# A change to a kernel

A Trainium2 kernel in Tile. Each change is traced through the code before it is run; then its result is given, and at the end why.

## The inputs

From the reference program:

~~~python
kernel_name = 'mk_conv_preact_d2_conv_nchw512_769f76'
~~~

The reference program's inputs, by name, type and shape:

~~~text
x: float32 [2, 512, 64, 64]
L0_conv_dw_w: float32 [512, 1, 3, 3]
L0_conv_dw_b: float32 [512]
L0_conv_ln_g: float32 [512]
L0_conv_ln_b: float32 [512]
L0_conv_off_w: float32 [512, 288]
L0_conv_off_b: float32 [288]
L0_conv_mask_w: float32 [512, 144]
L0_conv_mask_b: float32 [144]
L0_conv_in_w: float32 [512, 512]
L0_conv_in_b: float32 [512]
L0_conv_out_w: float32 [512, 512]
L0_conv_out_b: float32 [512]
L1_conv_Wq: float32 [64, 512]
L1_conv_Wk: float32 [64, 512]
L1_conv_Wv: float32 [512, 512]
L1_conv_align_w: float32 [64]
L1_conv_Wfc: float32 [512, 512]
L1_conv_bfc: float32 [512]
L1_conv_gamma: float32 [512]
L1_conv_beta: float32 [512]
~~~

## The kernel

This version passes the check below. Parts that the changes do not touch are left out, as marked.

~~~python
from collections import deque
from contextlib import ExitStack
import concourse.bass as bass
import concourse.tile as tile
from concourse import mybir
from concourse.masks import make_identity
from concourse._compat import with_exitstack
F32 = mybir.dt.float32
I32 = mybir.dt.int32
AF = mybir.ActivationFunctionType
ALU = mybir.AluOpType
AX = mybir.AxisListType
PSUM = bass.MemoryType.PSUM
DRAM = bass.MemoryType.DRAM
P = 128
NB = 2
C = 512
KB = C // P
H = W = 64
S = H * W
WP = W + 2
NPOS = WP * WP
XPL = 4420
G = 16
CG = C // G
NP = 9
GP = G * NP
CH = 512
NCH = S // CH
ROWS = CH // W
NT = S // P
NQ = NPOS // P
QLAST = NQ * P
CORNERS = (0, 1, WP, WP + 1)
DQ = 64
RND = 12582912.0
EPS = 1e-5
@with_exitstack
def general_path(ctx: ExitStack, tc: tile.TileContext, t_in: dict, out: bass.AP):
# ... lines 40 to 42 left out
    const = ctx.enter_context(tc.tile_pool(name="const", bufs=1))
    dram = ctx.enter_context(tc.tile_pool(name="dram", bufs=1, space=DRAM))
    tables = [dram.tile([NPOS * G, 4 * CG], F32, name=f"table{n}") for n in range(NB)]
    x1_d = [dram.tile([NCH, P, KB, CH], F32, name=f"x1_{n}") for n in range(NB)]
    c0_d = dram.tile([NCH, P, KB, CH], F32, name="c0")
    def load(name, shape, src=None, pool=const):
        t = pool.tile(shape, F32, name=f"{name}_sb")
        nc.sync.dma_start(t, t_in[name] if src is None else src)
        return t
    def load_w(name, cols, pool):
        return load(name, [P, KB, cols], t_in[name].rearrange("(kb p) m -> p kb m", p=P), pool)
    gmat = load("gmat", [P, P])
    ident = const.tile([P, P], F32, name="ident")
    make_identity(nc, ident)
    eps = const.tile([P, 1], F32, name="eps")
    nc.vector.memset(eps, EPS)
    stats2 = [const.tile([P, KB, NCH, 6], F32, name=f"stats2_{n}") for n in range(NB)]
    def group_norm(mv, k, small, psum):
        p1 = psum.tile([P, CH], F32, tag="st", name="gn_p1")
        nc.tensor.matmul(p1[:, : 2 * k], gmat, mv.rearrange("p k s -> p (k s)"), start=True, stop=True)
        gm = small.tile([P, k, 2], F32, name=f"gn_gm{k}")
        nc.vector.tensor_copy(gm.rearrange("p k s -> p (k s)"), p1[:, : 2 * k])
        d = small.tile([P, k], F32, name=f"gn_d{k}")
        nc.vector.tensor_sub(d, mv[:, :, 0], gm[:, :, 0])
        nc.vector.tensor_mul(d, d, d)
        p2 = psum.tile([P, CH], F32, tag="st", name="gn_p2")
        nc.tensor.matmul(p2[:, :k], gmat, d, start=True, stop=True)
        var = small.tile([P, k], F32, name=f"gn_var{k}")
        nc.vector.tensor_add(var, gm[:, :, 1], p2[:, :k])
        nc.scalar.activation(var, var, AF.Sqrt, bias=eps)
        sc = small.tile([P, k], F32, name=f"gn_sc{k}")
        nc.vector.reciprocal(sc, var)
        bi = small.tile([P, k], F32, name=f"gn_bi{k}")
        nc.vector.scalar_tensor_tensor(bi, gm[:, :, 0], -1.0, sc, ALU.mult, ALU.mult)
        return sc, bi
    with ExitStack() as l0:
        wp = l0.enter_context(tc.tile_pool(name="l0w", bufs=1))
        big = l0.enter_context(tc.tile_pool(name="l0big", bufs=4))
        cv = l0.enter_context(tc.tile_pool(name="l0conv", bufs=2))
        gp = l0.enter_context(tc.tile_pool(name="l0gather", bufs=4))
        sm = l0.enter_context(tc.tile_pool(name="l0small", bufs=2))
        ps = l0.enter_context(tc.tile_pool(name="l0ps", bufs=2, space=PSUM))
        xp = wp.tile([P, KB, XPL], F32, name="xp")
        for kb in range(KB):
# ... lines 87 to 104 left out
        ones = wp.tile([P, P], F32, name="ones_c")
        nc.vector.memset(ones, 1.0 / C)
        def build_table(n):
            for kb in range(KB):
                raw = []
                st = sm.tile([P, 8, 6], F32, name="gn_st")
                for h in range(2):
                    t = big.tile([P, S // 2], F32, tag="big", name="xraw")
# ... lines 113 to 116 left out
                mv = sm.tile([P, 1, 2], F32, name="gn_mv")
# ... lines 118 to 128 left out
            if QLAST < NPOS:
                z = sm.tile([(NPOS - QLAST) * G, 4 * CG], F32, name="zeros")
                nc.vector.memset(z, 0.0)
                nc.sync.dma_start(rows[QLAST * G :, :], z)
            for k in range(NQ):
                quad = big.tile([P, G, 4, CG], F32, tag="big", name="quad")
                for j, d in enumerate(CORNERS):
                    pq = ps.tile([P, C], F32, tag="mm", bufs=4, name="pq")
# ... lines 137 to 152 left out
        def features(n, ch):
            a = cv.tile([P, KB, CH], F32, tag="conv", name="conv")
            for kb in range(KB):
                acc = a[:, kb, :].rearrange("p (r c) -> p r c", c=W)
                img = xp[:, kb, :NPOS].rearrange("p (r c) -> p r c", c=WP)
                for tap in range(9):
                    r0 = ch * ROWS + tap // 3
                    src = img[:, r0 : r0 + ROWS, tap % 3 : tap % 3 + W]
                    wt = dw_w[:, kb, tap : tap + 1]
                    if tap == 0:
                        nc.vector.tensor_scalar(acc, src, wt, dw_b[:, kb : kb + 1], ALU.mult, ALU.add)
                    else:
                        nc.vector.scalar_tensor_tensor(acc, src, wt, acc, ALU.mult, ALU.add)
                yield
            def mean_over_c(src):
                p = ps.tile([P, CH], F32, tag="st", name="p_mean")
                for kb in range(KB):
                    nc.tensor.matmul(p, ones, src[:, kb, :], start=(kb == 0), stop=(kb == KB - 1))
                return p
            mu = mean_over_c(a)
            nc.vector.tensor_sub(a, a, mu.unsqueeze(1).to_broadcast([P, KB, CH]))
            f = cv.tile([P, KB, CH], F32, tag="feat", name="feat")
            nc.scalar.activation(f, a, AF.Square)
            yield
            var = mean_over_c(f)
            rstd = sm.tile([P, CH], F32, name="rstd", bufs=1)
            nc.scalar.activation(rstd, var, AF.Sqrt, bias=eps)
            nc.vector.reciprocal(rstd, rstd)
            yield
            nc.vector.tensor_mul(a, a, rstd.unsqueeze(1).to_broadcast([P, KB, CH]))
            for kb in range(KB):
                nc.scalar.activation(
                    f[:, kb, :], a[:, kb, :], AF.Gelu,
                    bias=ln_b[:, kb : kb + 1], scale=ln_g[:, kb : kb + 1],
                )
            feats[n, ch] = f
            yield
        points = {}
        def sampling(n, t):
            f = feats[n, t // 4]
            cols = slice((t % 4) * P, (t % 4 + 1) * P)
            po = ps.tile([P, C], F32, tag="mm", bufs=4, name="po")
# ... lines 195 to 198 left out
            xy = sm.tile([P, 2 * GP], F32, name="xy")
# ... lines 200 to 203 left out
            m = sm.tile([P, G, NP], F32, name="m")
# ... lines 205 to 207 left out
            r = sm.tile([P, 2 * GP], F32, name="r")
# ... lines 209 to 211 left out
            pos = sm.tile([P, GP], F32, name="pos", bufs=1)
            nc.vector.scalar_tensor_tensor(pos, r[:, GP:], float(WP), r[:, :GP], ALU.mult, ALU.add)
            idx = sm.tile([P, GP], I32, name="idx")
            nc.vector.scalar_tensor_tensor(idx, pos, float(G), gidx, ALU.mult, ALU.add)
            yield
            sx = sm.tile([P, G], F32, name="sx")
# ... lines 218 to 224 left out
            wt = sm.tile([P, GP, 4], F32, name="wt")
            lo = sm.tile([P, GP], F32, name="lo", bufs=1)
            hi = sm.tile([P, GP], F32, name="hi", bufs=1)
# ... lines 228 to 236 left out
        def step(queue):
            while queue:
                try:
                    next(queue[0])
                    return
                except StopIteration:
                    queue.popleft()
        def drain(queue):
            while queue:
                step(queue)
# ... lines 247 to 250 left out
        for n in range(NB):
            for t in range(NT):
                ch, sub = divmod(t, 4)
                if sub == 0:
                    res = big.tile([P, KB, CH], F32, tag="big", name="res")
                    nc.sync.dma_start(res, x_v[n, :, :, ch * CH : (ch + 1) * CH])
                    dT = big.tile([P, KB, CH], F32, tag="big", name="dT")
# ... lines 258 to 265 left out
                acc = sm.tile([P, G, CG], F32, name="acc")
                for g in range(G):
                    v = gp.tile([P, NP, 4 * CG], F32, name="v")
# ... lines 269 to 282 left out
                pt = ps.tile([P, KB, P], F32, tag="tr", name="p_tr")
# ... lines 284 to 286 left out
                if sub == 3:
                    for cb in range(KB):
                        py = ps.tile([P, C], F32, tag="mm", bufs=4, name="py")
# ... lines 290 to 304 left out
    with ExitStack() as l1:
        xc = l1.enter_context(tc.tile_pool(name="xc", bufs=10))
        bnp = l1.enter_context(tc.tile_pool(name="bnp", bufs=1))
        gamma = load("L1_conv_gamma", [P, KB], None, bnp)
        beta = load("L1_conv_beta", [P, KB], None, bnp)
        bst = bnp.tile([P, KB, NB * NCH, 6], F32, name="bst")
        last = []
        with ExitStack() as at:
            aw = at.enter_context(tc.tile_pool(name="l1w", bufs=1))
            kv = at.enter_context(tc.tile_pool(name="l1kv", bufs=1))
            wk2 = at.enter_context(tc.tile_pool(name="l1work", bufs=2))
            ps = at.enter_context(tc.tile_pool(name="l1ps", bufs=2, space=PSUM))
# ... lines 317 to 321 left out
            ones = aw.tile([P, P], F32, name="ones_k")
            nc.vector.memset(ones, 1.0)
            nmz = aw.tile([P, 4, DQ + 1], F32, name="nmz")
            nc.vector.memset(nmz, 0.0)
            wv = xc.tile([P, KB, C], F32, tag="xc", name="wv")
            nc.sync.dma_start(wv, t_in["L1_conv_Wv"].rearrange("(kb p) m -> p kb m", p=P))
            wc = aw.tile([P, KB, C], F32, name="wc")
            for cb in range(KB):
                pw = ps.tile([P, C], F32, tag="mm", name="pw")
# ... lines 331 to 336 left out
            for n in range(NB):
                mv = wk2.tile([P, KB, 2], F32, name="mv2")
# ... lines 339 to 341 left out
                kT = kv.tile([DQ + 1, S], F32, name="kT")
                nc.vector.memset(kT[DQ : DQ + 1, :], 1.0)
                vt = kv.tile([P, S // P, C], F32, name="vt")
                xs = []
                for ch in range(NCH):
                    xt = xc.tile([P, KB, CH], F32, tag="xc", name="xt")
# ... lines 348 to 354 left out
                    pk = ps.tile([P, CH], F32, tag="mm", name="pk")
# ... lines 356 to 360 left out
                    for sub in range(4):
                        pv = ps.tile([P, C], F32, tag="av", bufs=4, name="pv")
# ... lines 363 to 368 left out
                def queries(qb):
                    pq = ps.tile([P, CH], F32, tag="mm", name="pq")
# ... lines 371 to 374 left out
                    q = wk2.tile([DQ + 1, CH], F32, name="q")
                    nc.scalar.activation(q[:DQ, :], pq[:DQ, :], AF.Tanh)
                    nc.vector.tensor_scalar(q[:DQ, :], q[:DQ, :], al, None, ALU.mult)
                    mx = wk2.tile([P, 4, NCH], F32, name="mx")
                    for qi in range(4):
                        for j in range(NCH):
                            pm = ps.tile([P, CH], F32, tag="mm", name="pm")
# ... lines 382 to 387 left out
                    pn = ps.tile([P, CH], F32, tag="mm", name="pn")
# ... lines 389 to 393 left out
                for qb in range(NCH):
                    qn = queries(qb + 1) if qb + 1 < NCH else None
                    av = [ps.tile([P, CH], F32, tag="av", bufs=4, name=f"av{cb}") for cb in range(KB)]
                    tot = wk2.tile([P, CH], F32, name="tot", bufs=1)
                    def probs(kt):
                        pS = ps.tile([P, CH], F32, tag="st", name="pS")
                        nc.tensor.matmul(pS, kT[:, kt * P : (kt + 1) * P], q, start=True, stop=True)
                        e = wk2.tile([P, CH], F32, name="e", bufs=3)
                        nc.scalar.activation(e, pS, AF.Exp)
                        if kt == 0:
                            nc.vector.tensor_copy(tot, e)
                        else:
                            nc.vector.tensor_add(tot, tot, e)
                        return e
# ... lines 408 to 416 left out
                    pr = ps.tile([P, CH], F32, tag="mm", name="pr")
                    nc.tensor.matmul(pr, ones, tot, start=True, stop=True)
                    rin = wk2.tile([P, CH], F32, name="rin", bufs=1)
                    nc.vector.reciprocal(rin, pr)
                    ct = xc.tile([P, KB, CH], F32, tag="xc", name="ct")
                    for cb in range(KB):
                        nc.vector.tensor_mul(ct[:, cb, :], av[cb], rin)
                        pf = ps.tile([P, CH], F32, tag="mm", name="pf")
# ... lines 425 to 438 left out
        fin = l1.enter_context(tc.tile_pool(name="fin", bufs=4))
        bmv = bnp.tile([P, KB, 2], F32, name="bmv")
        for kb in range(KB):
            nc.vector.bn_aggr(bmv[:, kb, :], bst[:, kb, :, :].rearrange("p a b -> p (a b)"))
        bsc = bnp.tile([P, KB], F32, name="bsc")
# ... lines 444 to 446 left out
        bsh = bnp.tile([P, KB], F32, name="bsh")
        nc.vector.tensor_mul(bsh, bmv[:, :, 0], bsc)
        nc.vector.tensor_sub(bsh, beta, bsh)
        for n in reversed(range(NB)):
            for ch in range(NCH):
                xr = fin.tile([P, KB, CH], F32, name="xr")
                nc.sync.dma_start(xr, x1_d[n][ch])
                if n + 1 < NB:
                    ct = fin.tile([P, KB, CH], F32, name="cr")
# ... lines 456 to 465 left out
WIN = W + 4
PR, PC = 4, 8
SY, SX = PR + 4, PC + 4
SN = SY * SX
PX = W // PC
SEL0 = (PR - 1) * SX + PC - 1
NW = 25
NSEQ = NB * NCH
SUM_MAX = 1e20
SCORE_MAX = 40.0
@with_exitstack
def kernel_body(ctx: ExitStack, tc: tile.TileContext, t_in: dict, out: bass.AP):
    nc = tc.nc
    keep = ctx.enter_context(tc.tile_pool(name="keep", bufs=1))
    far = keep.tile([P, NSEQ], F32, name="far")
    sums = keep.tile([P, 2, 4 * G], F32, name="sums")
    nc.vector.memset(sums, 0.0)
    al = keep.tile([DQ, 2], F32, name="al_f")
# ... lines 484 to 487 left out
    with tc.tile_pool(name="flag", bufs=1) as fp, tc.tile_pool(name="flagps", bufs=1, space=PSUM) as fps:
        ident = fp.tile([P, P], F32, name="ident_f")
        make_identity(nc, ident)
        om1 = fp.tile([P, 1], F32, name="om1")
        nc.vector.tensor_reduce(om1, far, AX.X, ALU.max)
        nc.vector.tensor_scalar(om1, om1, 0.0, 2.0, ALU.is_gt, ALU.mult)
        sm1 = fp.tile([P, 1], F32, name="sm1")
# ... lines 495 to 497 left out
        pt = fps.tile([1, P], F32, name="pt_f")
        nc.tensor.transpose(pt, om1, ident)
        om2 = fp.tile([1, 1], F32, name="om2")
        nc.vector.tensor_reduce(om2, pt, AX.X, ALU.max)
        pa = fps.tile([1, 1], F32, name="pa_f")
        nc.tensor.matmul(pa, al[:, 1:2], al[:, 0:1], start=True, stop=True)
        nc.vector.tensor_max(om2, om2, pa)
        beyond = keep.tile([1, 1], I32, name="beyond")
# ... lines 506 to 511 left out
def window_path(ctx: ExitStack, tc: tile.TileContext, t_in: dict, out: bass.AP, far: bass.AP, sums: bass.AP):
# ... lines 513 to 515 left out
    const = ctx.enter_context(tc.tile_pool(name="wconst", bufs=1))
    dram = ctx.enter_context(tc.tile_pool(name="wdram", bufs=1, space=DRAM))
    x1_d = [dram.tile([NCH, P, KB, CH], F32, name=f"wx1_{n}") for n in range(NB)]
    c0_d = dram.tile([NCH, P, KB, CH], F32, name="wc0")
    wc_d = dram.tile([P, KB, C], F32, name="wvfc")
    v_d = [[dram.tile([P, 7, C // 2], F32, name=f"wv{n}_{k}") for k in range(S // P // 2)] for n in range(NB)]
    def load(name, shape, src=None, pool=const, **kw):
        t = pool.tile(shape, F32, name=f"{name}_sb", **kw)
        nc.sync.dma_start(t, t_in[name] if src is None else src)
        return t
    def load_w(name, cols, pool, **kw):
        return load(name, [P, KB, cols], t_in[name].rearrange("(kb p) m -> p kb m", p=P), pool, **kw)
    gmat = load("gmat", [P, P])
    ident = const.tile([P, P], F32, name="ident")
    make_identity(nc, ident)
    eps = const.tile([P, 1], F32, name="eps")
    nc.vector.memset(eps, EPS)
    stats2 = [const.tile([P, KB, NCH, 6], F32, name=f"stats2_{n}") for n in range(NB)]
    norm0 = []
    early = const.tile([P, 2, CH], F32, name="early")
    wkq = early.rearrange("p a q -> p (a q)")[:, : KB * 3 * DQ].rearrange("p (kb k d) -> p kb k d", kb=KB, k=3)
    al = const.tile([P, 1], F32, name="al2")
    def group_norm_steps(mv, k, small, psum, result):
        p1 = psum.tile([P, CH], F32, tag="mm", name="gn_p1")
        nc.tensor.matmul(p1[:, : 2 * k], gmat, mv.rearrange("p k s -> p (k s)"), start=True, stop=True)
        yield
        gm = small.tile([P, k, 2], F32, name=f"gn_gm{k}")
        nc.vector.tensor_copy(gm.rearrange("p k s -> p (k s)"), p1[:, : 2 * k])
        d = small.tile([P, k], F32, name=f"gn_d{k}")
# ... lines 545 to 547 left out
        p2 = psum.tile([P, CH], F32, tag="mm", name="gn_p2")
        nc.tensor.matmul(p2[:, :k], gmat, d, start=True, stop=True)
        yield
        var = small.tile([P, k], F32, name=f"gn_var{k}")
# ... lines 552 to 554 left out
        sc = small.tile([P, k], F32, name=f"gn_sc{k}")
        nc.vector.reciprocal(sc, var)
        bi = small.tile([P, k], F32, name=f"gn_bi{k}")
        nc.vector.scalar_tensor_tensor(bi, gm[:, :, 0], -1.0, sc, ALU.mult, ALU.mult)
        result += [sc, bi]
    def group_norm(mv, k, small, psum):
        result = []
        for _ in group_norm_steps(mv, k, small, psum, result):
            pass
        return result
    with ExitStack() as l0:
        wp = l0.enter_context(tc.tile_pool(name="w0w", bufs=1))
        io = l0.enter_context(tc.tile_pool(name="w0io", bufs=1))
        cv = l0.enter_context(tc.tile_pool(name="w0conv", bufs=1))
        sm = l0.enter_context(tc.tile_pool(name="w0small", bufs=1))
        ps = l0.enter_context(tc.tile_pool(name="w0ps", bufs=4, space=PSUM))
        xt_d = [dram.tile([WIN, WIN, C], F32, name=f"xt_{n}") for n in range(NB)]
        xn = wp.tile([P, KB, ROWS + 2, W], F32, name="xn")
        in_w = wp.tile([P, KB, C], F32, name="in_w")
        bt = wp.tile([P, G, 2 * PX, PR * PC], F32, name="bt")
        awT = wp.tile([P, G, P], F32, name="awT")
        img = [bt.rearrange("p g q d -> p (g q d)")[:, h * S : (h + 1) * S] for h in range(2)]
        img += [
            io.tile([P, PX, C], F32, tag="patch", name=f"img{h}", bufs=2).rearrange("p q c -> p (q c)") for h in range(2)
        ]
        for kb in range(KB):
            for h in range(2):
                eng = nc.sync if h else nc.scalar
                eng.dma_start(img[kb][:, h * (S // 2) : (h + 1) * (S // 2)], x_v[0, :, kb, h * (S // 2) : (h + 1) * (S // 2)])
        nc.sync.dma_start(in_w, t_in["L0_conv_in_w"].rearrange("(kb p) m -> p kb m", p=P))
        in_b = load("L0_conv_in_b", [P, KB], t_in["L0_conv_in_b"].rearrange("(kb p) -> p kb", p=P), wp)
        dw_w = load("L0_conv_dw_w", [P, KB, 9], None, wp)
        dw_b = load("L0_conv_dw_b", [P, KB], None, wp)
        ln_g = load("L0_conv_ln_g", [P, KB], None, wp)
        ln_b = load("L0_conv_ln_b", [P, KB], None, wp)
        om_w = wp.tile([P, KB, 3, NP, G], F32, name="om_w_pg")
        om_b = wp.tile([P, 3, NP, G], F32, name="om_b_pg")
        om_w0 = cv.tile([P, KB, 3 * GP], F32, tag="feat", name="om_w_sb")
        nc.sync.dma_start(om_w0, t_in["om_w"].rearrange("(kb p) m -> p kb m", p=P))
        om_b0 = cv.tile([P, 3 * GP], F32, tag="dT", name="om_b_sb", bufs=2)
        nc.sync.dma_start(om_b0, t_in["om_b"].partition_broadcast(P))
        for kb in range(KB):
            nc.gpsimd.tensor_copy(om_w[:, kb], om_w0[:, kb].rearrange("p (a g k) -> p a k g", a=3, k=NP))
# ... lines 598 to 600 left out
        ones = wp.tile([P, P], F32, name="ones_c")
        nc.vector.memset(ones, 1.0 / C)
        id32 = wp.tile([P, 32], F32, name="id32")
# ... lines 604 to 606 left out
        sel = wp.tile([P, SEL0 + SN], F32, name="sel")
# ... lines 608 to 612 left out
        edge = io.tile([P, C], F32, tag="res", name="edge", bufs=4)
        nc.sync.dma_start(edge, t_in["L0_conv_in_b"].partition_broadcast(P))
        nc.vector.tensor_scalar(edge, edge, -1.0, None, ALU.mult)
        for n in range(NB):
            for e in (0, 1, WIN - 2, WIN - 1):
                nc.sync.dma_start(xt_d[n][e], edge[:WIN, :])
                nc.sync.dma_start(xt_d[n][2 : H + 2, e, :], edge[:H, :])
        gn = {}
        def image_stats(n):
            mv = sm.tile([P, KB, 2], F32, name="gn_mv")
            room = [early[:, 0], early[:, 1], io.tile([P, CH], F32, name="xraw")] if n else []
            pieces, ahead = deque((kb, h) for kb in range(KB) for h in range(NCH)), deque()
            for kb in range(KB):
                st = sm.tile([P, NCH, 6], F32, name="gn_st")
                for h in range(NCH):
                    if n == 0:
                        t = img[kb][:, h * CH : (h + 1) * CH]
                    else:
                        while len(ahead) < 3 and pieces:
                            k2, h2 = pieces.popleft()
                            ahead.append(room[len(pieces) % 3])
                            nc.scalar.dma_start(ahead[-1], x_v[n, :, k2, h2 * CH : (h2 + 1) * CH])
                        t = ahead.popleft()
                    nc.vector.bn_stats(st[:, h, :], t)
                    yield
                nc.vector.bn_aggr(mv[:, kb, :], st.rearrange("p a b -> p (a b)"))
            yield
            result = []
            yield from group_norm_steps(mv, KB, sm, ps, result)
            sc, bi = result
            gn[n] = [sm.tile([P, KB], F32, name=f"gn_{k}{n}") for k in ("scale", "bias")]
            nc.vector.tensor_copy(gn[n][0], sc)
            nc.vector.tensor_copy(gn[n][1], bi)
        def project(i):
            n, ch = divmod(i, NCH)
            sc, bi = gn[n]
            lo, hi = max(ch * ROWS - 1, 0), min(ch * ROWS + ROWS + 1, H)
            r0 = lo - (ch * ROWS - 1)
            raws = deque()
            def read(kb):
                if i == 0:
                    raws.append(img[kb][:, lo * W : hi * W].rearrange("p (r c) -> p r c", c=W))
                else:
                    t = io.tile([P, ROWS + 2, W], F32, name="raw", bufs=3)
                    nc.sync.dma_start(t[:, : hi - lo, :].rearrange("p r c -> p (r c)"), x_v[n, :, kb, lo * W : hi * W])
                    raws.append(t[:, : hi - lo, :])
            for kb in range(3):
                read(kb)
            yield
            if ch == 0:
                nc.gpsimd.memset(xn[:, :, 0, :], 0.0)
            if ch == NCH - 1:
                nc.gpsimd.memset(xn[:, :, ROWS + 1, :], 0.0)
            for kb in range(KB):
                nc.scalar.activation(
                    xn[:, kb, r0 : r0 + hi - lo, :], raws.popleft(),
                    AF.Identity, bias=bi[:, kb : kb + 1], scale=sc[:, kb : kb + 1],
                )
                if kb + 3 < KB:
                    read(kb + 3)
                yield
            for t in range(ROWS // 2):
                pq = ps.tile([P, C], F32, tag="mm", name="pq")
                for kb in range(KB):
                    nc.tensor.matmul(
                        pq, xn[:, kb, 1 + 2 * t : 3 + 2 * t, :].rearrange("p r c -> p (r c)"), in_w[:, kb, :],
                        start=(kb == 0), stop=(kb == KB - 1),
                    )
                yield
                xj = io.tile([P, C], F32, name="xj", bufs=2)
                nc.scalar.copy(xj, pq)
                for r in range(2):
                    nc.sync.dma_start(xt_d[n][2 + ch * ROWS + 2 * t + r, 2 : W + 2, :], xj[r * W : (r + 1) * W, :])
                yield
        feats = {}
        def features(i):
            a = cv.tile([P, KB, CH], F32, tag="conv", name="conv")
            def tap_of(kb, tap):
                dy, dx = tap // 3, tap % 3 - 1
                acc = a[:, kb, :].rearrange("p (r c) -> p r c", c=W)
                src = xn[:, kb, dy : dy + ROWS, max(dx, 0) : W + min(dx, 0)]
                return acc[:, :, max(-dx, 0) : W + min(-dx, 0)], src, dw_w[:, kb, tap : tap + 1]
            for kb in range(KB):
                dst, src, wt = tap_of(kb, 1)
                nc.scalar.activation(dst, src, AF.Identity, bias=dw_b[:, kb : kb + 1], scale=wt)
            yield
            for kb in range(KB):
                for tap in (0, 2, 3, 4, 5, 6, 7, 8):
                    dst, src, wt = tap_of(kb, tap)
                    nc.vector.scalar_tensor_tensor(dst, src, wt, dst, ALU.mult, ALU.add)
                    if tap < 8:
                        yield
                if kb == 1:
                    tot = sm.tile([P, CH], F32, tag="tot", name="tot")
                    nc.gpsimd.tensor_add(tot, a[:, 0, :], a[:, 1, :])
                elif kb > 1:
                    nc.gpsimd.tensor_add(tot, tot, a[:, kb, :])
                yield
            def mean_over_c(tot):
                p = ps.tile([P, CH], F32, tag="mm", name="p_mean")
                nc.tensor.matmul(p, ones, tot, start=True, stop=True)
                return p
            mu = mean_over_c(tot)
            yield
            nc.vector.tensor_sub(a, a, mu.unsqueeze(1).to_broadcast([P, KB, CH]))
            f = cv.tile([P, KB, CH], F32, tag="feat", name="feat")
            for kb in range(KB):
                nc.scalar.activation(f[:, kb, :], a[:, kb, :], AF.Square)
                if kb == 1:
                    sq = sm.tile([P, CH], F32, tag="tot", name="sq")
                    nc.gpsimd.tensor_add(sq, f[:, 0, :], f[:, 1, :])
                elif kb > 1:
                    nc.gpsimd.tensor_add(sq, sq, f[:, kb, :])
            yield
            var = mean_over_c(sq)
            rstd = sm.tile([P, CH], F32, tag="tot", name="rstd")
            nc.scalar.activation(rstd, var, AF.Sqrt, bias=eps)
            yield
            nc.vector.reciprocal(rstd, rstd)
            nc.vector.tensor_mul(a, a, rstd.unsqueeze(1).to_broadcast([P, KB, CH]))
            yield
            for kb in range(KB):
                nc.scalar.activation(
                    f[:, kb, :].rearrange("p (c q) -> p c q", c=PC), a[:, kb, :].rearrange("p (q c) -> p c q", c=PC),
                    AF.Gelu, bias=ln_b[:, kb : kb + 1], scale=ln_g[:, kb : kb + 1],
                )
                if kb % 2:
                    feats[i] = f
                    yield
        def weights(i):
            f = feats.pop(i)
            o = sm.tile([P, 3, NP, 4 * G], F32, name="o")
            aw = sm.tile([P, 5, 5, 4 * G], F32, name="aw")
            nc.gpsimd.memset(aw.rearrange("p y x q -> p (y x q)"), 0.0)
            for t in range(4):
                po = ps.tile([P, CH], F32, tag="mm", name="po")
# ... lines 749 to 762 left out
            tx = sm.tile([P, 2, 3, NP, 4 * G], F32, tag="tx", name="tx")
# ... lines 764 to 772 left out
            sx = sm.tile([P, 4 * G], F32, name="sx")
            nc.vector.tensor_reduce(sx, m.rearrange("p k q -> p q k"), AX.X, ALU.add)
            rs = sm.tile([P, 4 * G], F32, name="rs")
# ... lines 776 to 780 left out
            my = sm.tile([P, 3, NP, 4 * G], F32, name="my")
# ... lines 782 to 785 left out
            for k in (4, 0, 1, 2, 3, 5, 6, 7, 8):
                kx, ky = divmod(k, 3)
                dst = aw[:, ky : ky + 3, kx : kx + 3, :]
                pk = dst if k == 4 else sm.tile([P, 3, 3, 4 * G], F32, tag="pk", name="pk")
# ... lines 790 to 796 left out
            at = sm.tile([P, G, 4, 32], F32, tag="tx", name="at")
# ... lines 798 to 801 left out
            for b in range(4):
                pt = ps.tile([P, 4, P], F32, tag="mm", name="p_tr")
# ... lines 804 to 808 left out
        def fetch(i, s):
            if i >= NSEQ:
                return
            n, ch = divmod(i, NCH)
            t = io.tile([P, PX, C], F32, name="patch", bufs=2)
            for p in range(PX):
                nc.sync.dma_start(
                    t[:SN, p, :], xt_d[n][ch * ROWS + PR * s : ch * ROWS + PR * s + SY, PC * p : PC * p + SX, :]
                )
            patches[i, s] = t
        def sample(i):
            n, ch = divmod(i, NCH)
            at = [awT[32 * t : 32 * t + NW].rearrange("w g (c s r p) -> w c r g s p", c=2, s=2, r=PR) for t in range(4)]
            for d0 in range(0, PR * PC, 4):
                pb = ps.tile([P, 4, 2 * PX * G], F32, tag="big", bufs=2, name="pb")
# ... lines 824 to 833 left out
            def read(cb):
                res[cb] = io.tile([P, CH], F32, name="res", bufs=4)
                nc.sync.dma_start(res[cb], x_v[n, :, cb, ch * CH : (ch + 1) * CH])
            dT = cv.tile([P, KB, CH], F32, tag="dT", name="dT", bufs=2)
            for s in range(2):
                xp = patches.pop((i, s))
                for cb in range(KB):
                    pa = ps.tile([P, PX, 4, PR * PC], F32, tag="big", bufs=2, name="pa")
# ... lines 842 to 858 left out
            for cb in range(KB):
                py = ps.tile([P, CH], F32, tag="mm", name="py")
# ... lines 861 to 869 left out
                yield
        def run(*generators):
            for gen in generators:
                for _ in gen:
                    pass
        class Chain:
            def __init__(self, stage, i):
                self.steps = stage(i) if 0 <= i < NSEQ else iter(())
            def __call__(self, steps=1):
                for _ in range(steps):
                    next(self.steps, None)
            def rest(self):
                for _ in self.steps:
                    pass
        def period(y, v, m, w, f, g, p, more):
            p()
            y()
            v(4)
            more()
            f(4)
            more()
            y()
            for taps in (9, 7, 6, 6):
                m(2)
                w()
                f(taps)
                w()
                if taps in (7, 9):
                    more()
            w()
            m()
            w()
            m()
            f()
            y()
            f()
            m()
            p()
            w(2)
            y(2)
            w()
            m()
            p()
            f()
            w(2)
            p()
            y(2)
            more()
            f()
            y()
            m()
            p()
            for k, steps in enumerate((1, 2, 2, 2)):
                p()
                w(steps)
                if k == 0:
                    f()
                p()
                if k == 2:
                    more()
                if k < 3:
                    m()
                if k == 0:
                    f()
                if k == 2:
                    g()
            w()
        def next_to_last(y, v, m, w):
            y()
            w(8)
            v(4)
            for steps, tiles in ((1, 2), (1, 2), (2, 2), (1, 1)):
                m(2)
                w(steps)
                y(tiles)
            for _ in range(4):
                m(2)
                w(2)
            w(2)
        def image_norm(n):
            mv = const.tile([P, KB, 2], F32, name=f"mv2_{n}")
            for k in range(KB):
                nc.vector.bn_aggr(mv[:, k, :], stats2[n][:, k, :, :].rearrange("p a b -> p (a b)"))
            yield
            yield from group_norm_steps(mv, KB, const, ps, norm0)
        def last_period(y, v, m, _):
# ... lines 956 to 958 left out
            for steps in (2, 2, 2, 1):
                m(2)
                y(steps)
                next(norm, None)
            for _ in range(8):
                m()
                next(norm, None)
            for _ in norm:
                pass
        def value_weights():
            wv, wf = [cv.tile([P, KB, C], F32, tag="dT", name=name, bufs=2) for name in ("wv", "wf")]
            nc.sync.dma_start(wv, t_in["L1_conv_Wv"].rearrange("(kb p) m -> p kb m", p=P))
            nc.sync.dma_start(wf, t_in["wfcT"].rearrange("(kb p) m -> p kb m", p=P))
            for cb in range(KB):
                pw = ps.tile([P, C], F32, tag="mm", name="pw")
                for kb in range(KB):
                    nc.tensor.matmul(
                        pw, wv[:, kb, cb * P : (cb + 1) * P], wf[:, kb, :], start=(kb == 0), stop=(kb == KB - 1)
                    )
                t = io.tile([P, C], F32, tag="res", name="wc_part", bufs=4)
                nc.scalar.copy(t, pw)
                nc.sync.dma_start(wc_d[:, cb, :], t)
                yield
        def output_bias():
            pb = ps.tile([P, C], F32, tag="mm", name="p_bias")
            for cb in range(KB):
                for kb in range(KB):
                    nc.tensor.matmul(
                        pb[:, cb : cb + 1], out_w[:, kb, cb * P : (cb + 1) * P], in_b[:, kb : kb + 1],
                        start=(kb == 0), stop=(kb == KB - 1),
                    )
            nc.vector.tensor_add(out_b, out_b, pb[:, :KB])
            yield
        run(image_stats(0), project(0), value_weights(), features(0), project(1))
        v = Chain(weights, 0)
        v(23)
        run(features(1), project(2), output_bias())
        fetch(0, 0)
        fetch(0, 1)
        later, y, f = image_stats(1), Chain(sample, NSEQ), Chain(features, 2)
        with tc.manual_schedule():
            f()
            for i in range(NSEQ):
                if i == NCH - 3:
                    run(later)
                    for k, name in enumerate(("wkT", "wqT", "wkT")):
                        nc.sync.dma_start(wkq[:, :, k, :], t_in[name].rearrange("(kb p) m -> p kb m", p=P))
                    for h in range(2):
                        nc.sync.dma_start(al[h * DQ : (h + 1) * DQ, :], t_in["L1_conv_align_w"])
                w, m, g = Chain(weights, i + 1), Chain(sample, i), Chain(features, i + 3)
                if i + 2 >= NSEQ:
                    (next_to_last if i + 1 < NSEQ else last_period)(y, v, m, w)
                    y, v = m, w
                    continue
                period(y, v, m, w, f, g, Chain(project, i + 3), lambda: next(later, None))
                y, v, f = m, w, g
            y.rest()
    with ExitStack() as l1, tc.manual_schedule():
        cp = l1.enter_context(tc.tile_pool(name="w1c", bufs=NCH, reuse_waits="tile"))
        bnp = l1.enter_context(tc.tile_pool(name="w1bnp", bufs=1))
        bst = bnp.tile([P, KB, NB * NCH, 6], F32, name="bst")
        last, res = [], []
        HC = C // 2
        HQ = CH // 2
        NPAIR = S // P // 2
        with ExitStack() as at, ExitStack() as inner:
            aw = at.enter_context(tc.tile_pool(name="w1w", bufs=1))
            wk = at.enter_context(tc.tile_pool(name="w1work", bufs=2))
            iw = l1.enter_context(tc.tile_pool(name="w1in", bufs=1, side="right", reuse_waits="tile"))
            vw = inner.enter_context(tc.tile_pool(name="w1v", bufs=3, side="right"))
            vv = inner.enter_context(tc.tile_pool(name="w1vv", bufs=3, side="right"))
            ps = at.enter_context(tc.tile_pool(name="w1ps", bufs=1, space=PSUM))
            def bank(i, name):
                return ps.tile([P, CH], F32, tag=f"A{i}", name=name)
            class Bank:
                def tile(self, shape, dtype, tag, name):
                    return ps.tile(shape, dtype, tag="A5", name=name)
            pixels = {}
            ones = iw.tile([P, P], F32, name="ones_k")
            nc.vector.memset(ones, 1.0)
            def chunk(n, ch, queue):
                t = cp.tile([P, KB, CH], F32, tag="c", name="xt")
                queue.dma_start(t, x1_d[n][ch])
                return t
            def load_pixels(n, i):
                pair = [chunk(n, 2 * i + h, nc.scalar if n or i == 0 else nc.sync) for h in range(2)]
                return pair, [cp.tile([P, 2, 2, CH], F32, tag="c", name=name) for name in ("xsa", "xsb")]
            def sum_pixels(engine, pair, sums):
                (a1, a2), (sa, sb) = [x.rearrange("p (j r) q -> p j r q", j=2) for x in pair], sums
                engine.tensor_add(sa[:, 0], a2[:, 0], a2[:, 1])
                engine.tensor_sub(sa[:, 1], sa[:, 0], a1[:, 0])
                engine.tensor_sub(sb[:, 0], a1[:, 0], a2[:, 0])
                engine.tensor_sub(sb[:, 1], a1[:, 1], sa[:, 1])
            def value_output():
                t = wk.tile([P, KB, C], F32, tag="x", name="wc", bufs=1)
                nc.sync.dma_start(t, wc_d)
                return t
            def sum_value_output(wc):
                t = wk.tile([P, 2, 4, HC], F32, tag="tx", name="wcs", bufs=1)
                b = wc.rearrange("p (j r) (l c) -> p j r l c", j=2, l=2)
                nc.vector.tensor_sub(t[:, :, 0, :], b[:, 0, :, 1, :], b[:, 0, :, 0, :])
                nc.vector.tensor_sub(t[:, :, 1, :], b[:, 1, :, 1, :], t[:, :, 0, :])
                nc.vector.tensor_sub(t[:, :, 2, :], b[:, 1, :, 1, :], b[:, 0, :, 1, :])
                nc.vector.tensor_sub(t[:, :, 3, :], t[:, :, 1, :], b[:, 1, :, 0, :])
                return t
            def normalize(t, sc, bi):
                for kb in range(KB):
                    nc.scalar.activation(
                        t[:, kb, :], t[:, kb, :], AF.Identity, bias=bi[:, kb : kb + 1], scale=sc[:, kb : kb + 1]
                    )
# ... lines 1069 to 1071 left out
            def second_norm():
                mv = bnp.tile([P, KB, 2], F32, name="mv2")
                for k in range(KB):
                    nc.vector.bn_aggr(mv[:, k, :], stats2[1][:, k, :, :].rearrange("p a b -> p (a b)"))
                yield
                yield from group_norm_steps(mv, KB, bnp, Bank(), norms[1])
            norms = [norm0, []]
            later = second_norm()
            w7 = aw.tile([P, 2, 7, HC], F32, name="w7")
# ... lines 1081 to 1087 left out
            kq = iw.tile([P, NCH, CH], F32, name="kq")
            qs, tots, made, vs, v7s = {}, {}, {}, {}, {}
            def queries(qb):
                rows = slice(DQ * (1 - qb % 2), DQ * (2 - qb % 2))
                nc.vector.tensor_scalar(kq[rows, qb, :], kq[rows, qb, :], al[rows], None, ALU.mult)
                q = vw.tile([P, CH], F32, name="q", bufs=2)
                for h in range(2):
                    nc.vector.tensor_copy(q[h * DQ : (h + 1) * DQ, :], kq[rows, qb, :])
                qs[qb] = q
            def produce(qb, kp):
                pS = ps.tile([P, 2, CH], F32, tag="st", name="pS")
# ... lines 1099 to 1103 left out
                e = vw.tile([P, 4, HQ], F32, name="e")
                nc.scalar.activation(e.rearrange("p a q -> p (a q)"), pS.rearrange("p h q -> p (h q)"), AF.Exp)
                tt = vw.tile([P, 3, HQ], F32, name="tt")
                t3 = wk.tile([P, HQ], F32, name="t3", bufs=NPAIR + 2)
# ... lines 1108 to 1112 left out
                if kp == 0:
                    tots[qb] = vw.tile([P, CH], F32, name="tot", bufs=2)
# ... lines 1115 to 1119 left out
            def operands(b, tt):
                return (b(0), b(2), tt[:, 0, :], tt[:, 1, :], b(3), tt[:, 2, :])
            def values(n, i, t):
# ... lines 1123 to 1136 left out
                v = vv.tile([P, 7, HC], F32, name="v")
                u = vw.tile([P, 4, HQ], F32, tag="e", name="u")
# ... lines 1139 to 1150 left out
                nc.sync.dma_start(v_d[n][4 * i + t], v)
            def output_weights(wf):
                nc.scalar.copy(w7[:, :, 0, :], wf[0][:, :, 0, :])
                nc.scalar.copy(w7[:, :, 1, :], wf[1][:, :, 0, :])
                nc.scalar.copy(w7[:, :, 5, :], wf[1][:, :, 1, :])
                nc.vector.tensor_sub(w7[:, :, 6, :], wf[0][:, :, 0, :], wf[0][:, :, 1, :])
                nc.vector.tensor_add(w7[:, :, 3, :], wf[0][:, :, 1, :], wf[1][:, :, 1, :])
                nc.vector.tensor_sub(w7[:, :, 2, :], w7[:, :, 3, :], w7[:, :, 0, :])
                nc.vector.tensor_sub(w7[:, :, 4, :], w7[:, :, 1, :], w7[:, :, 2, :])
            def load_values(n, kp, queue=nc.sync):
                v = vv.tile([P, 7, HC], F32, name="v")
                queue.dma_start(v[:, :6, :], v_d[n][kp][:, :6, :])
                return v
            def load_seventh(n, kp):
                v = wk.tile([P, HC], F32, name="v7", bufs=13)
                nc.sync.dma_start(v, v_d[n][kp][:, 6, :])
                return v
            for n in range(NB):
# ... lines 1169 to 1171 left out
                for j in range(2 if n == 0 else 0):
                    wf.append(vv.tile([P, 7, HC], F32, name="v")[:, :4, :].rearrange("p (r i) c -> p r i c", r=2))
# ... lines 1174 to 1177 left out
                for i in range(NCH // 2):
# ... lines 1179 to 1181 left out
                    pk = ps.tile([P, 2, CH], F32, tag="st", name="pk")
# ... lines 1183 to 1206 left out
                for qb in range(NCH):
                    acc = {}
                    for kp in range(NPAIR + 2):
                        if kp + 2 < NPAIR:
                            produce(qb, kp + 2)
                        if kp == NPAIR - 1:
                            pr = ps.tile([P, 2, CH], F32, tag="st", name="pr")[:, 0, :]
# ... lines 1214 to 1216 left out
                            tx = wk.tile([P, 2, 4, HQ], F32, tag="tx", name="tx", bufs=1)
# ... lines 1218 to 1221 left out
                            rin = wk.tile([P, CH], F32, name="rin", bufs=1)
# ... lines 1223 to 1226 left out
                        if kp == 2:
                            xq = wk.tile([P, KB, CH], F32, tag="x", name="xq", bufs=1)
# ... lines 1229 to 1258 left out
                    ct = cp.tile([P, KB, CH], F32, tag="c", name="ct")
                    u = wk.tile([P, 2, 2, HQ], F32, tag="u", name="u", bufs=1)
# ... lines 1261 to 1267 left out
                    if n + 1 == NB and qb + 1 == NCH:
                        inner.close()
                        rp = l1.enter_context(tc.tile_pool(name="w1res", bufs=NCH - 2, side="right", reuse_waits="tile"))
                        for ch in range(2, NCH):
                            res.append(rp.tile([P, KB, CH], F32, tag="xr", name="xr"))
# ... lines 1273 to 1303 left out
                    def finish_chunk(qb=qb, ct=ct, p7=p7, rin=rin):
                        t = wk.tile([P, 2, 2, HQ], F32, tag="u", name="t7", bufs=1)
# ... lines 1306 to 1328 left out
        fin = l1.enter_context(tc.tile_pool(name="w1fin", bufs=3, reuse_waits="tile"))
        def fetch(ch):
            tiles = []
            for k, src in enumerate((c0_d, x1_d[0])):
                pool, tag = (fin, f"r{k}") if ch < 3 else ((cp, "c"), (rp, "xr"))[k]
                tiles.append(pool.tile([P, KB, CH], F32, tag=tag, name=f"r{k}"))
                nc.sync.dma_start(tiles[k], src[ch])
            return tiles
        ready = [fetch(ch) for ch in range(3)]
        bmv = bnp.tile([P, KB, 2], F32, name="bmv")
        for kb in range(KB):
            nc.vector.bn_aggr(bmv[:, kb, :], bst[:, kb, :, :].rearrange("p a b -> p (a b)"))
        bsc = bnp.tile([P, KB], F32, name="bsc")
# ... lines 1342 to 1344 left out
        bsh = bnp.tile([P, KB], F32, name="bsh")
# ... lines 1346 to 1383 left out
def kernel(**inputs):
# ... lines 1385 to 1388 left out
    for name, a in _arrays(inputs).items():
        arrays[f"in_{name}"] = a
        aps[name] = nc.dram_tensor(f"in_{name}", a.shape, mybir.dt.from_np(a.dtype), kind="ExternalInput").ap()
    out = nc.dram_tensor("out_0", (NB, C, H, W), F32, kind="ExternalOutput").ap()
# ... lines 1393 to 1397 left out
~~~

## The check

Each version is built for the chip and then run in the instruction-level simulator with its race detector on. The run must end, and the outputs must be finite and agree with the reference within bounds. A version can fail by a data race, a semaphore race, a deadlock, NaN or inf, wrong values, a read of memory that it has not written, or a refusal by the build. The simulator fills memory that was never written with NaN and refuses most reads of bytes that still belong to an earlier tile. Tile gives a tile its slot at its first write; tiles of one tag take their slots in the order in which the code first writes them, while other ready work may be reordered; a deadlock over slots is found when the kernel is built.

## Change 1, to the kernel above

~~~diff
--- before.py
+++ after.py
@@ -598,6 +598,11 @@
         nc.gpsimd.tensor_copy(om_b, om_b0.rearrange("p (a g k) -> p a k g", a=3, k=NP))
         out_w = load_w("L0_conv_out_w", C, wp)
         out_b = load("L0_conv_out_b", [P, KB], None, wp)
+        wv = cv.tile([P, KB, C], F32, tag="dT", name="wv", bufs=2)
+        nc.sync.dma_start(wv, t_in["L1_conv_Wv"].rearrange("(kb p) m -> p kb m", p=P))
+        wf = [io.tile([P, C], F32, tag="res", name="wf", bufs=4) for _ in range(KB)]
+        for kb in range(KB):
+            nc.sync.dma_start(wf[kb], t_in["wfcT"][kb * P : (kb + 1) * P, :])
         ones = wp.tile([P, P], F32, name="ones_c")
         nc.vector.memset(ones, 1.0 / C)
         id32 = wp.tile([P, 32], F32, name="id32")
@@ -610,13 +615,14 @@
             sel[:, SEL0 : SEL0 + 5 * SX].rearrange("p (y x) -> p y x", x=SX)[:, :, :5],
             id32[:, :NW].rearrange("p (y x) -> p y x", x=5),
         )
-        edge = io.tile([P, C], F32, tag="res", name="edge", bufs=4)
+        edge = io.tile([P, ROWS + 2, W], F32, name="raw", bufs=3).rearrange("p r c -> p (r c)")[:, :C]
         nc.sync.dma_start(edge, t_in["L0_conv_in_b"].partition_broadcast(P))
         nc.vector.tensor_scalar(edge, edge, -1.0, None, ALU.mult)
-        for n in range(NB):
-            for e in (0, 1, WIN - 2, WIN - 1):
-                nc.sync.dma_start(xt_d[n][e], edge[:WIN, :])
-                nc.sync.dma_start(xt_d[n][2 : H + 2, e, :], edge[:H, :])
+        def border():
+            for n in range(NB):
+                for e in (0, 1, WIN - 2, WIN - 1):
+                    nc.sync.dma_start(xt_d[n][e], edge[:WIN, :])
+                    nc.sync.dma_start(xt_d[n][2 : H + 2, e, :], edge[:H, :])
         gn = {}
         def image_stats(n):
             mv = sm.tile([P, KB, 2], F32, name="gn_mv")
@@ -650,7 +656,7 @@
             r0 = lo - (ch * ROWS - 1)
             raws = deque()
             def read(kb):
-                if i == 0:
+                if i < 3:
                     raws.append(img[kb][:, lo * W : hi * W].rearrange("p (r c) -> p r c", c=W))
                 else:
                     t = io.tile([P, ROWS + 2, W], F32, name="raw", bufs=3)
@@ -686,7 +692,7 @@
                 yield
         feats = {}
         def features(i):
-            a = cv.tile([P, KB, CH], F32, tag="conv", name="conv")
+            a = cv.tile([P, KB, CH], F32, tag="dT", name="conv", bufs=2) if i == 1 else cv.tile([P, KB, CH], F32, tag="conv", name="conv")
             def tap_of(kb, tap):
                 dy, dx = tap // 3, tap % 3 - 1
                 acc = a[:, kb, :].rearrange("p (r c) -> p r c", c=W)
@@ -695,7 +701,8 @@
             for kb in range(KB):
                 dst, src, wt = tap_of(kb, 1)
                 nc.scalar.activation(dst, src, AF.Identity, bias=dw_b[:, kb : kb + 1], scale=wt)
-            yield
+                if i < 2 or kb == KB - 1:
+                    yield
             for kb in range(KB):
                 for tap in (0, 2, 3, 4, 5, 6, 7, 8):
                     dst, src, wt = tap_of(kb, tap)
@@ -966,16 +973,13 @@
             for _ in norm:
                 pass
         def value_weights():
-            wv, wf = [cv.tile([P, KB, C], F32, tag="dT", name=name, bufs=2) for name in ("wv", "wf")]
-            nc.sync.dma_start(wv, t_in["L1_conv_Wv"].rearrange("(kb p) m -> p kb m", p=P))
-            nc.sync.dma_start(wf, t_in["wfcT"].rearrange("(kb p) m -> p kb m", p=P))
             for cb in range(KB):
                 pw = ps.tile([P, C], F32, tag="mm", name="pw")
                 for kb in range(KB):
                     nc.tensor.matmul(
-                        pw, wv[:, kb, cb * P : (cb + 1) * P], wf[:, kb, :], start=(kb == 0), stop=(kb == KB - 1)
+                        pw, wv[:, kb, cb * P : (cb + 1) * P], wf[kb], start=(kb == 0), stop=(kb == KB - 1)
                     )
-                t = io.tile([P, C], F32, tag="res", name="wc_part", bufs=4)
+                t = io.tile([P, C], F32, tag="xj", name="wc_part", bufs=2)
                 nc.scalar.copy(t, pw)
                 nc.sync.dma_start(wc_d[:, cb, :], t)
                 yield
@@ -989,15 +993,69 @@
                     )
             nc.vector.tensor_add(out_b, out_b, pb[:, :KB])
             yield
-        run(image_stats(0), project(0), value_weights(), features(0), project(1))
-        v = Chain(weights, 0)
-        v(23)
-        run(features(1), project(2), output_bias())
-        fetch(0, 0)
-        fetch(0, 1)
+        run(image_stats(0))
         later, y, f = image_stats(1), Chain(sample, NSEQ), Chain(features, 2)
+        def more():
+            next(later, None)
         with tc.manual_schedule():
+            p0, p1, p2 = [Chain(project, i) for i in range(3)]
+            f0, f1, v, products = Chain(features, 0), Chain(features, 1), Chain(weights, 0), value_weights()
+            p0()
+            for kb in range(KB):
+                p0()
+                f0()
+            for t in range(4):
+                p0(2)
+                f0(8)
+            border()
+            p1(3)
+            f1()
+            next(products)
+            p1()
+            f1(2)
+            next(products)
+            p1()
+            f1()
+            f1(6)
+            f0(2)
+            p1(4)
+            f1(12)
+            f0()
+            p1(2)
+            f0()
+            p1()
+            f0(2)
+            p1()
+            f1(14)
+            next(products)
+            p2(5)
             f()
+            for t in range(4):
+                v()
+                more()
+                more()
+                v()
+            fetch(0, 0)
+            fetch(0, 1)
+            f1()
+            v()
+            f1()
+            v()
+            p2(2)
+            v(2)
+            p2(2)
+            v()
+            f1()
+            v(3)
+            p2(2)
+            f1()
+            p2()
+            f1(2)
+            p2()
+            v(6)
+            next(products)
+            run(output_bias())
+            v()
             for i in range(NSEQ):
                 if i == NCH - 3:
                     run(later)
@@ -1010,7 +1068,7 @@
                     (next_to_last if i + 1 < NSEQ else last_period)(y, v, m, w)
                     y, v = m, w
                     continue
-                period(y, v, m, w, f, g, Chain(project, i + 3), lambda: next(later, None))
+                period(y, v, m, w, f, g, Chain(project, i + 3), more)
                 y, v, f = m, w, g
             y.rest()
     with ExitStack() as l1, tc.manual_schedule():
~~~

### Trace

1. Hunks in order.
 - Setup: `wv` is loaded early into `cv` tag `dT` (bufs=2), and four `wf` tiles into `io` tag `res` (bufs=4).
 - `edge` moves from tag `res` to tag `raw` (bufs=3, viewed as [P,640] and cut to 512). The border writes move into `border()`.
 - `project` reads `img` for i < 3.
 - `features(1)` puts its `conv` tile in tag `dT`. For i < 2 its first phase yields four times.
 - `value_weights` uses the preloaded operands, and `wc_part` moves to tag `xj` (bufs=2).
 - The prologue becomes hand interleaving of `p0,p1,p2,f0,f1,v,products,f`, inside `tc.manual_schedule()`.
 - The `period` call passes `more`.

2. `wv`, `wf`. `wv` is [P,4,512] F32, 8192 bytes, the same as a `dT` tile. `wf[kb]` is [P,512], 2048 bytes, from rows kb*128 to kb*128+127 of `wfcT`, which equals the former `wf[:, kb, :]`. The matmul contracts `wv[:, kb, cb*128:...]` against it, so the values agree. `next(products)` occurs four times, and each call emits one cb, so all four are emitted.

3. `edge`. Ten rows of 64 make 640 columns and the first 512 are kept. It is written by the DMA and negated in place, then read only in `border()`. `project(1)` and `project(2)` no longer allocate `raw`, so the next users come at `project(3)`. `border()` comes before `fetch(0, 0)`, so the border rows are written in DRAM before they are read. Closed by that order.

4. `img` lifetime. `img[2]` and `img[3]` occupy both `patch` slots, and `fetch` needs those. `project` has 1 + 4 + 8 = 13 yields. `p2(5)` emits the three reads, then the four activations with the last read, so every `img` view is consumed before `fetch(0, 0)`. `img[0..1]` live in `bt`; its uses in `sample` are partly left out, but `sample(0)` starts only in the loop. Rows for i=2 are 15 to 24, in range.

5. `xn` order. It is one buffer.
 - `p0`: 1 + 4 + 4*2 = 13, finished before `p1`.
 - `f0`: 4 activation yields, then `f0(8)` four times makes 36; each kb gives 7 + 1 = 8 yields, so all taps are out before `p1(3)` writes kb 0 and 1.
 - `p1`: 3, 4, 5 (all activations), then 9, 11, 12, 13. `f1`'s kb 0 follows `p1(3)`; kb 1 and 2 follow the fourth step; kb 3 follows the fifth. Each producer precedes its reader.
 - `f1`: 1, 3, 4, 10, 22, 36; all taps are emitted before `p2(5)` overwrites `xn`. The remaining single steps and `f1(2)` bring it to 42, the full count.
 This place is in order.

6. Other pools. `conv` for i=1 takes the `dT` slot that `om_b0` leaves after its gpsimd copy; `wv` holds the other. Both end before the loop. `f()` for i=2 takes the single `conv` slot after `f0(2)` emitted the last Gelu. `v` steps: 8 + 1 + 1 + 2 + 1 + 3 + 6 + 1 = 23, as in the former `v(23)`; the body of `weights` is partly left out.

7. Tag `tot`. `sm` has bufs=1, and `tot`, `sq` and `rstd` all use `tag="tot"` with no bufs override, so one slot serves all of them. Formerly one `features` generator ran to its end before the next. Does the new interleaving keep two of them live?
 `f0` steps: 37 issues the mean matmul on `tot`; 38 subtracts, squares and writes `sq`; 39 issues `var = mean_over_c(sq)` and writes `rstd`; 40 issues `nc.vector.reciprocal(rstd, rstd)` and the multiply; 41 and 42 are Gelu.
 `f1` steps: 1–4 activations, 5–12 kb 0, 13–20 kb 1, 21–28 kb 2, 29–36 kb 3. The line `nc.gpsimd.tensor_add(tot, a[:, 0, :], a[:, 1, :])` falls in step 20, further adds in 28 and 36, and the reader, the mean matmul, in 37.

8. By hand at the critical place. After `f1(6)`, `f1` stands at 10. `f0(2)` runs 37 and 38, so `sq` of chunk 0 holds the slot with its reader still unwritten. `p1(4)` follows. Then `f1(12)` runs 11 to 22, and step 20 makes the first write of chunk 1's `tot`. Only afterwards comes `f0()`, step 39, which reads `sq` and first writes `rstd`.
 First writes of the tag are therefore: `tot`(0), `sq`(0), `tot`(1), `rstd`(0), and the rest of chunk 1 later. Slots go in that order.

9. Can this resolve by waiting? `tot`(1) on gpsimd waits for `sq`(0) to be released by the `var` matmul. That matmul is on TensorE, a different queue, behind only `p1` work, so that wait alone could end. Next, `rstd`(0), written by ScalarE, must wait until `tot`(1) is released, which needs `f1` step 37. Step 37 needs the adds of steps 28 and 36, hence the kb 2 and kb 3 taps on VectorE.
 Of those, only the taps of steps 21 and 22 are ahead. The others are in `f1(14)` (23 to 36), which the code writes after the second lone `f0()`, step 40. Step 40 places `nc.vector.reciprocal(rstd, rstd)` on VectorE ahead of them. The Trainium skill's PSUM page states that the VectorE queue is strict FIFO. So reciprocal waits for `rstd`(0), `rstd`(0) waits for `tot`(1)'s release, and that release waits for VectorE taps queued behind reciprocal. The cycle is closed.

10. Could reordering break the cycle? There is no data dependency of the `f1` taps on `rstd`(0), so a free scheduler could move those taps ahead. But this stretch lies under `with tc.manual_schedule():`, whose hand-placed steps indicate that written order is kept. A stricter program-order allocator would stop even earlier, at `tot`(1), where `sq`(0)'s reader is not yet emitted. Either way ends in the same class. Whether the slot chain would still drain, were writing order not kept, is the remaining doubt.

11. Remaining places. `feat` (one slot) is used by `f0`; `f1` step 38 writes its own after nine `v` steps. Whether all readers of `f` are out by then lies in unseen lines of `weights`, though the loop over four `po` tiles matches the first eight steps. `wc_part` in `xj` is short-lived. `later` uses `early` and `xraw`; `wkq` fills `early` only after `run(later)`.

12. Weighing. Data flow and step counts agree everywhere else. The one fault is the single `tot` slot shared by two overlapping `features` generators: chunk 1's `tot` is placed between chunk 0's `sq` and `rstd`, and VectorE's order closes a cycle. It does not depend on timing. The forecast is a deadlock over slots, expected when the kernel is built.

Verdict before the run: it deadlocks (chance of passing: 8 in 100).

### Result

The version deadlocked.

~~~text
DeadlockException: Deadlock detected!
Tile rstd_436 (needed by I-437, InstActivation from kernel.py::736) is waiting for a slot of tag 'tot' of pool 'w0small' (bufs=1); all of that tag's slots are held by tot_430.
If the tiles on a line above must be live at the same time, raise bufs= for their tag or give some of them another tag.
  line 1451, in kernel: with tile.TileContext(nc) as tc:
~~~

## Trying a fix

Steps 8 and 9 found it: `rstd_436` is chunk 0's `rstd`, first written by I-437, and `tot_430` is chunk 1's `tot`, placed by `f1(12)` in the one slot of tag `tot`. Step 20 of `f1` has to follow step 40 of `f0`.

~~~diff
--- before.py
+++ after.py
@@ -1020,5 +1020,5 @@
             f0(2)
             p1(4)
-            f1(12)
+            f1(9)
             f0()
             p1(2)
@@ -1027,5 +1027,5 @@
             f0(2)
             p1()
-            f1(14)
+            f1(17)
             next(products)
             p2(5)
~~~

`f1` now stops at 19, before it creates `tot`, and `f1(17)` brings it to 36 after `f0` has finished. The tag's order becomes `tot`, `sq`, `rstd` of chunk 0, then chunk 1's. No space is added, and every tap still precedes `p2(5)`. The remaining risk is a second fault hidden by the first, likeliest in the single `feat` slot, whose readers in `weights` are partly left out. Chance of passing: 87 in 100.

The patched version passed the check.

The run confirms that with chunk 1's `tot` created after `f0` ends, the cycle is gone; no chip ran the patched version. It is a cure, and it gives up only the overlap of `f1`'s steps 20 to 22 with `f0`'s steps 39 to 42. "has to follow step 40" is too strong: it leaves out a separate slot, and the cycle needs `tot` placed before step 39's `rstd`. The feared `feat` fault, resting on left-out lines of `weights`, did not show.

## Why change 1 failed

Tiles of one tag are first written in the order in which the code writes them, so in a one-slot tag a tile's release may not depend on work queued behind a user of that tag's next tile. The trace takes VectorE's in-order queue from the Trainium skill. In the starting kernel `run(...)` finished `features(0)` before `features(1)` began, so the two calls' tiles never alternated in the slot.

On a chip. The build stops while the instructions are being ordered, so no program exists and nothing reaches a chip.

The trace in hindsight. The forecast was right. Steps 7 to 9 decided it, with the first-write order `sq`(0), `tot`(1), `rstd`(0). Step 10 also offers a stop "even earlier, at `tot`(1)", but the build stopped at chunk 0's `rstd`, with chunk 1's `tot` already in the slot. Step 10's doubt, that the chain "would still drain" if written order were not kept, did not save the build; the run does not test that case. That manual scheduling keeps written order was a guess there, and the patched version, which only moves three steps of `f1`, agrees with it. Steps 4, 6 and 11 lean on left-out lines of `sample` and `weights`.

To carry over. When two calls of one generator that used to run one after the other are interleaved by hand, list the first writes and last reads of each shared tag in the new written order, and check that each slot can be released without work queued behind a user of the tile that waits for it. With `bufs=1` that is simply the tag's next tile.
